# A change to a kernel

A Trainium2 kernel in Tile. Each change is traced through the code before it is run; then its result is given, and at the end why.

## The inputs

From the reference program:

~~~python
kernel_name = 'mk_adaln_d2_jaxref_r4_88abc0'
~~~

The reference program's inputs, by name, type and shape:

~~~text
L0_attn_hidden_states: float32 [16, 512, 256]
L0_attn_Wq: float32 [256, 256]
L0_attn_Wk: float32 [256, 256]
L0_attn_Wv: float32 [256, 256]
L0_attn_Wlr: float32 [32, 256]
L0_attn_Wg: float32 [256, 256]
L0_attn_Wo: float32 [256, 256]
L0_attn_cq: float32 [256, 4]
L0_attn_ck: float32 [256, 4]
L0_attn_cv: float32 [256, 4]
L0_attn_W_in_init: float32 [1, 4, 16, 16]
L0_attn_W_out_init: float32 [1, 4, 16, 16]
L0_attn_ln_g: float32 [16]
L0_attn_ln_b: float32 [16]
L0_ffn_U1: float32 [256, 64]
L0_ffn_V1: float32 [64, 1024]
L0_ffn_b1: float32 [1024]
L0_ffn_U2: float32 [1024, 64]
L0_ffn_V2: float32 [64, 256]
L0_ffn_b2: float32 [256]
L0_c: float32 [16, 256]
L0_wmod: float32 [256, 1536]
L1_attn_w_attn: float32 [768, 256]
L1_attn_w_proj: float32 [256, 256]
L1_ffn_W_r: float32 [256, 256]
L1_ffn_W_k: float32 [256, 256]
L1_ffn_W_v: float32 [256, 256]
L1_ffn_mu_r: float32 [256]
L1_ffn_mu_k: float32 [256]
L1_c: float32 [16, 256]
L1_wmod: float32 [256, 1536]
~~~

## The kernel

This version passes the check below. Parts that the changes do not touch are left out, as marked.

~~~python
import math
from contextlib import ExitStack
import numpy as np
import concourse.bass as bass
import concourse.tile as tile
from concourse import mybir
from concourse._compat import with_exitstack
F32 = mybir.dt.float32
BF16 = mybir.dt.bfloat16
AF = mybir.ActivationFunctionType
ALU = mybir.AluOpType
AX = mybir.AxisListType
PSUM = bass.MemoryType.PSUM
P = 128
B, T, C = 16, 512, 256
H, D, R = 16, 16, 4
CH = 16
TB = 64
HB = 8
NR = HB // 2
NH = B // HB
NU = NH * (T // TB)
PT = 32
NPC = TB // PT
CPP = PT // CH
WIN, NGLOB = 64, 4
assert TB == WIN
NS = 4
NPART = 3
F, RANK = 1024, 64
EPS = 1e-5
FAR = -(2.0**100)
STEPS = dict(recur=7, prepare=12, mlp=9, later=31)
def fast_weights_constants():
    first = (np.arange(CH) != 0).astype(np.float32)
    both = np.zeros((P, P + CH), np.float32)
    both[:, :P] = np.eye(P, dtype=np.float32)
    both[:, P:] = first[None, :]
    return both
def attention_masks():
    q = np.tile(np.arange(WIN), 2)[:, None]
    seen = []
    for first, second in ((True, False), (False, True), (False, False)):
        for odd in range(2):
            j = (np.arange(2 * WIN)[None, :] + WIN * (1 - odd)) % (2 * WIN)
            inner = (j > q) & (j <= q + WIN)
            if first:
                inner = inner & (j >= WIN)
            if second:
                inner = inner | (j < NGLOB)
            seen.append(inner)
    m = np.concatenate([*seen, *(s.T for s in seen)], 1)
    return np.ascontiguousarray(np.where(m, 0.0, FAR).astype(np.float32))
def parity_scales():
    ch = np.arange(P)
    even = (ch // D) % 2 == 0
    s = 1.0 / math.sqrt(D)
    group, slot = ch // 32, ch % 32
    part = slot // NS < NPART
    sel = -((slot[:, None] % NS == np.arange(NS)[None, :]) & part[:, None]).astype(np.float32)
    k2, pair, _ = np.unravel_index(np.arange(32), (2, 4, NGLOB))
    selg = np.stack(
        [(group[:, None] == pair) & (slot[:, None] % NS == 2 * k2 + e) & part[:, None] for e in range(2)], 1
    ).astype(np.float32)
    ones_g = np.tile(np.arange(8)[None, :] == (4 * k2 + pair)[:, None], (NR, 1))
    parts = [
        np.stack([even * s, ~even * s, even, ~even], 1),
        group[:, None] == np.arange(4)[None, :],
        sel,
        -selg.reshape(P, -1),
        ones_g,
    ]
    return np.ascontiguousarray(np.concatenate([p.astype(np.float32) for p in parts], 1))
@with_exitstack
def adaln_blocks(ctx: ExitStack, tc: tile.TileContext, a: dict, out: bass.AP):
    nc = tc.nc
    mul, add, sub = ALU.mult, ALU.add, ALU.subtract
    const = ctx.enter_context(tc.tile_pool(name="const", bufs=1))
    dram = ctx.enter_context(tc.tile_pool(name="dram", bufs=1, space=bass.MemoryType.DRAM))
    ps_w = ctx.enter_context(tc.tile_pool(name="ps_w", bufs=1, space=PSUM))
    ps = ctx.enter_context(tc.tile_pool(name="ps", bufs=3, space=PSUM))
    ps_a = ctx.enter_context(tc.tile_pool(name="ps_a", bufs=4, space=PSUM))
    nc.scalar.preload_act_table_set("natural_log_exp_and_others")
    def ctile(shape, name):
        return const.tile(shape, F32, tag=name, name=name)
    def bank(name):
        return ps.tile([P, 512], F32, tag="bank", name=name)
    def abank(name):
        return ps_a.tile([P, 512], F32, tag="abank", name=name)
    RING = dict(a=3, b=3, c=6, d=2)
    def t2k(stream, name, shape=None):
        return work.tile(shape or [P, 512], F32, tag=f"t2k_{stream}", name=name, bufs=RING[stream])
    def t4k(stream, name, shape):
        return work.tile(shape, F32, tag=f"t4k_{stream}", name=name, bufs=dict(b=1, c=2)[stream])
    blocks = ctile([P, P + CH], "blocks")
    nc.sync.dma_start(blocks, a["blocks"])
    ident = blocks[:, :P]
    within = const.tile([P, R * D, CH], BF16, tag="within", name="within")
    nc.vector.tensor_copy(within, blocks[:, P:].unsqueeze(1).to_broadcast([P, R * D, CH]))
    within = within.rearrange("p x t -> p (x t)")
    def weight(name, rows, cols):
        t = ctile([P, rows // P, cols], f"w_{name}")
        nc.sync.dma_start(t, a[name].rearrange("(k p) m -> p k m", p=P))
        return t
    def plain(name, shape):
        t = ctile(shape, f"c_{name}")
        nc.sync.dma_start(t, a[name])
        return t
    w_qkv = [weight(n, C, C) for n in ("WqT", "WkT", "WvT")]
    conv_w = []
    for n in ("cq", "ck", "cv"):
        t = ctile([P, 2, 4], f"w_{n}")
        nc.sync.dma_start(t, a[n].rearrange("(k p) j -> p k j", p=P))
        nc.vector.tensor_scalar(t[:, :, 3:4], t[:, :, 3:4], 1.0, None, add)
        conv_w.append(t)
    w_lr = weight("WlrT", C, 2 * H)
    w_g = weight("WgT", C, C)
    w_o = weight("WoT", C, C)
# ... lines 119 to 130 left out
    bias2 = const.tile([NPART, C], BF16, tag="bias2", name="bias2")
# ... lines 132 to 143 left out
    ones_bf = const.tile([NPART, P], BF16, tag="ones_bf", name="ones_bf")
    nc.vector.memset(ones_bf, 1.0)
    sel_bf = const.tile([P, NS + 64], BF16, tag="sel_bf", name="sel_bf")
    nc.vector.tensor_copy(sel_bf, marks[:, 8 : 72 + NS])
    sel, selg = sel_bf[:, :NS], sel_bf[:, NS:].rearrange("p (n k) -> p n k", n=2)
    masks = const.tile([P, 12, P], BF16, tag="masks", name="masks")
    ident_bf = const.tile([P, P], BF16, tag="ident_bf", name="ident_bf")
# ... lines 151 to 154 left out
    def inverse_root(x):
        nc.scalar.activation(x, x, AF.Ln)
        nc.scalar.activation(x, x, AF.Exp, scale=-0.5)
    def log_sigmoid_tail(src, tmp):
        nc.scalar.activation(tmp, src, AF.Abs)
        nc.scalar.activation(tmp, tmp, AF.Exp, scale=-1.0)
        nc.scalar.activation(tmp, tmp, AF.Ln, bias=1.0)
    def in_parts(engine, parts, x, rest):
        for n in range(NPART):
            engine.tensor_copy(parts[n], x)
            if n < NPART - 1:
                engine.tensor_tensor(rest, x, parts[n], sub)
                x = rest
    def run(burst, after):
        with tc.high_priority():
            for k, args in enumerate(burst):
                ins = nc.scalar.activation(*args[0], **args[1])
                for dep in after if k == 0 else ():
                    tc.add_manual_dep(
                        ins.ins,
                        dep.ins.name,
                        mybir.DependencyInfo(mybir.DependencyClass.Sync, mybir.DependencyReason.DATA),
                        reason="one load of the table",
                    )
                if k > 0:
                    tc.keep_in_program_order(ins)
            back = nc.scalar.preload_act_table_set("natural_log_exp_and_others")
            tc.keep_in_program_order(back)
    def sigmoid(src, tmp):
        log_sigmoid_tail(src, tmp)
        nc.vector.scalar_tensor_tensor(tmp, src, 0.0, tmp, ALU.min, sub)
        nc.scalar.activation(tmp, tmp, AF.Exp)
    gates = dram.tile([4, B, C], F32, tag="gates", name="gates")
    mods = []
    with tc.tile_pool(name="mod", bufs=1) as mp:
        masks_f = mp.tile([P, 12, P], F32, tag="masks_f", name="masks_f")
        nc.sync.dma_start(masks_f, a["masks"].rearrange("p (n k) -> p n k", n=12))
        nc.vector.tensor_copy(masks, masks_f)
        b2_row = mp.tile([1, C], F32, tag="b2_row", name="b2_row")
        nc.sync.dma_start(b2_row, a["V2b"][RANK:])
        b2_parts = mp.tile([1, NPART, C], BF16, tag="b2_parts", name="b2_parts")
# ... lines 196 to 198 left out
        wp = mp.tile([P, 2, C], F32, tag="wp", name="wp")
        nc.sync.dma_start(wp, a["w_projT"].rearrange("(k p) m -> p k m", p=P))
        for par in range(2):
            nc.vector.tensor_scalar(w_proj[:, :, par, :], wp, parity[:, 2 + par : 3 + par], None, mul)
        for layer in range(2):
            cT = mp.tile([P, 2, B], F32, tag="cT", name=f"cT{layer}")
            nc.sync.dma_start(cT, a[f"c{layer}T"].rearrange("(k p) b -> p k b", p=P))
            sig = mp.tile([P, 2, B], F32, tag="sig", name=f"sig{layer}")
            sigmoid(cT, sig)
            nc.vector.tensor_tensor(cT, cT, sig, mul)
            wm = mp.tile([P, 2, 6 * C], F32, tag="wm", name=f"wm{layer}")
            nc.sync.dma_start(wm, a[f"wmod{layer}"].rearrange("(k p) m -> p k m", p=P))
            m = ctile([P, 4, 2, B], f"mod{layer}")
            pm = bank(f"pm{layer}")
            for n, part in enumerate((0, 1, 3, 4)):
                for half in range(2):
                    dst = pm[:, (2 * n + half) * B : (2 * n + half + 1) * B]
# ... lines 216 to 221 left out
            for n in (1, 3):
                nc.vector.tensor_scalar(m[:, n], m[:, n], 1.0, None, add)
            mods.append(m)
            pg = bank(f"pg{layer}")
            for n, part in enumerate((2, 5)):
                for k in range(2):
                    nc.tensor.matmul(
# ... lines 229 to 234 left out
            mag = mp.tile([B, 2 * C], F32, tag="mag", name=f"mag{layer}")
            nc.scalar.activation(mag, pg[:B, :], AF.Abs)
            nc.vector.tensor_scalar(mag, mag, 0.25, None, ALU.max)
            sgn = mp.tile([B, 2 * C], F32, tag="sgn", name=f"sgn{layer}")
            nc.vector.tensor_scalar(sgn, pg[:B, :], 0.0, 2.0, ALU.is_ge, mul)
            nc.vector.scalar_tensor_tensor(mag, sgn, -1.0, mag, add, mul)
            if layer == 1:
                nc.vector.tensor_scalar(mag[:, C:], mag[:, C:], 0.5, None, mul)
            nc.sync.dma_start(
                gates[2 * layer : 2 * layer + 2].rearrange("n b c -> b n c"),
                mag.rearrange("b (n c) -> b n c", n=2),
            )
    tails = ctile([P, 6, B, 3], "tails")
    kglob = ctile([P, B, 48], "kglob")
    nc.gpsimd.memset(kglob, 0.0)
    vglob = [ctile([P, 2, C], f"vglob{half}") for half in range(NH)]
    for v in vglob:
        nc.gpsimd.memset(v, 0.0)
    maxima = [const.tile([P, P], BF16, tag=f"maxima{n}", name=f"maxima{n}") for n in range(2)]
    for m in maxima:
        nc.gpsimd.memset(m, 0.0)
    hlast = ctile([P, 2, B, 1], "hlast")
    spilled = {}
    def spill(name, shape):
        spilled[name] = dram.tile(shape, F32, tag=name, name=name)
        return spilled[name]
    stage = ctx.enter_context(tc.tile_pool(name="stage", bufs=2))
    work = ctx.enter_context(tc.tile_pool(name="work", bufs=2))
    rec = ctx.enter_context(tc.tile_pool(name="rec", bufs=2))
    def hidden(stream, name, cols=TB):
        t = work.tile([P, 2 * HB * (TB + 1)], F32, tag=f"hT_{stream}", name=name, bufs=1)
        return t[:, : 2 * HB * cols].rearrange("p (k b t) -> p k b t", k=2, b=HB)
    def pair(t, k, r):
        return t[:, k, 2 * r : 2 * r + 2, :].rearrange("p e t -> p (e t)")
    def norm_T(x, layer, which, b0, tag, hT):
        m = mods[layer]
        mv = work.tile([P, NR, 2], F32, tag="mv", name=f"mv_{tag}")
        for r in range(NR):
            st = work.tile([P, 6], F32, tag="st", name=f"st_{tag}_{r}", bufs=4)
            nc.vector.bn_stats(st, x[:, r, :])
            nc.vector.bn_aggr(mv[:, r, :], st)
        rs = work.tile([P, NR], F32, tag="rs", name=f"rs_{tag}")
        nc.gpsimd.tensor_scalar(rs, mv[:, :, 1], EPS, None, add)
        nc.gpsimd.tensor_tensor(rs, rs, mhalf.to_broadcast([P, NR]), ALU.pow)
        off = work.tile([P, NR], F32, tag="off", name=f"off_{tag}")
        nc.vector.scalar_tensor_tensor(off, mv[:, :, 0], -1.0, rs, mul, mul)
        for r2 in range(NR // 2):
            pt = bank(f"pt_{tag}_{r2}")
            for n in range(2):
                r = 2 * r2 + n
                xn = work.tile([P, C], F32, tag="xn", name=f"xn_{tag}_{r}", bufs=2)
                nc.scalar.activation(xn, x[:, r, :], AF.Identity, scale=rs[:, r : r + 1], bias=off[:, r : r + 1])
                for k in range(2):
                    nc.tensor.transpose(pt[:, (2 * n + k) * P : (2 * n + k + 1) * P], xn[:, k * P : (k + 1) * P], ident)
            for n in range(2):
                for k in range(2):
                    for e in range(2):
                        b = 4 * r2 + 2 * n + e
                        col = (2 * n + k) * P + e * TB
                        nc.scalar.activation(
                            hT[:, k, b, :],
                            pt[:, col : col + TB],
                            AF.Identity,
                            scale=m[:, 2 * which + 1, k, b0 + b : b0 + b + 1],
                            bias=m[:, 2 * which, k, b0 + b : b0 + b + 1],
                        )
            yield
    def load_gate(stream, n, b, tag):
        gt = work.tile([P, 2, C], F32, tag=f"gate_{stream}", name=f"gate_{tag}", bufs=dict(b=1, c=2)[stream])
        src = gates[n, b : b + 4, :].rearrange("(r e) c -> e r c", e=2)
        for e in range(2):
            nc.sync.dma_start(gt[e * TB : (e + 1) * TB], src[e].partition_broadcast(TB))
        return gt.rearrange("p b c -> p (b c)")
    def gated_residual(stream, x, b2, po, gt, tag):
        up = t2k(stream, f"up_{tag}")
        nc.vector.tensor_tensor(up, po, gt, mul)
        xs = x[:, 2 * b2 : 2 * b2 + 2, :].rearrange("p b c -> p (b c)")
        nc.gpsimd.tensor_tensor(xs, xs, up, add)
    def place(u):
        return u % NH, u // NH
    def rows(src, u, e):
        half, tb = place(u)
        src = src[half * HB : (half + 1) * HB, tb * TB : (tb + 1) * TB, :]
        return src.rearrange("(r e) t c -> e t r c", e=2)[e]
    def load_x(u, name, tag, bufs):
        x = stage.tile([P, NR, C], F32, tag=tag, name=name, bufs=bufs)
        for e in range(2):
            nc.sync.dma_start(x[e * TB : (e + 1) * TB], rows(a["x"], u, e))
        return x
    def prepare(u):
        half, tb = place(u)
        b0 = half * HB
        bs = slice(b0, b0 + HB)
        for pc in range(NPC):
            for n in "qkvo":
                spill(f"{n}{u}_{pc}", [HB, H, D, PT])
            spill(f"lr{u}_{pc}", [HB, H, 2, PT])
        x = load_x(u, f"xa{u}", "xa", 1)
        hT = hidden("a", f"hTa{u}")
        yield from norm_T(x, 0, 0, b0, f"a{u}", hT)
        hf = [hT[:, k].rearrange("p b t -> p (b t)") for k in range(2)]
        pp = bank(f"plr{u}")
        for k in range(2):
            nc.tensor.matmul(pp[: 2 * H, :], lhsT=w_lr[:, k, :], rhs=hf[k], start=k == 0, stop=k == 1)
        lrT = t2k("a", f"lrT{u}", [P, HB, TB])[: 2 * H]
        nc.scalar.copy(lrT.rearrange("p b t -> p (b t)"), pp[: 2 * H, :])
        for pc in range(NPC):
            nc.sync.dma_start(
                spilled[f"lr{u}_{pc}"].rearrange("b h j t -> (h j) b t"),
                lrT[:, :, pc * PT : (pc + 1) * PT],
            )
        for n in range(3):
            ys, convs = [], []
            for k2 in range(2):
# ... lines 349 to 351 left out
                for k in range(2):
# ... lines 353 to 358 left out
                    )
                ppb = pp.rearrange("p (b t) -> p b t", b=HB)
                xp = work.tile([P, HB, TB + 3], F32, tag="xp", name=f"xp{tag}", bufs=2)
                if tb == 0:
                    nc.gpsimd.memset(xp[:, :, 0:3], 0.0)
                else:
                    nc.gpsimd.tensor_copy(xp[:, :, 0:3], tg)
                nc.scalar.copy(xp[:, :, 3:], ppb)
                if tb < T // TB - 1:
                    nc.gpsimd.tensor_copy(tg, xp[:, :, TB:])
                nc.scalar.activation(ppb, ppb, AF.Copy, scale=conv_w[n][:, k2, 3:4])
                for j in range(3):
                    ins = nc.vector.scalar_tensor_tensor(
                        ppb, xp[:, :, j : j + TB], conv_w[n][:, k2, j : j + 1], ppb, mul, add
                    )
                ys.append((t2k("a", f"y{tag}", [P, HB, TB]), ppb))
                convs.append(ins)
                yield
            run([((y, ppb, AF.Silu), {}) for y, ppb in ys], convs)
            for k2, (y, _) in enumerate(ys):
                for pc in range(NPC):
                    nc.sync.dma_start(
                        spilled[f"{'qkv'[n]}{u}_{pc}"][:, k2 * H // 2 : (k2 + 1) * H // 2].rearrange(
# ... lines 382 to 385 left out
            yield
        gT = spill(f"gT{u}", [P, 2, HB * TB])
        for k2 in range(2):
            pp = bank(f"pgate{u}_{k2}")
# ... lines 390 to 396 left out
    XW = R * D
    fw = ps_w.tile([P, 512], F32, tag="fw", name="fw")
    def fast(half):
        t = fw[:, 4 * half * XW : 4 * (half + 1) * XW]
        part = lambda n, m: t[:, n * XW : (n + m) * XW].rearrange("p (r d) -> p r d", d=D)
        at = [XW]
        def some(n):
            at[0] += n
            return t[:, at[0] - n : at[0]]
        sums = dict(mx_k=some(R), mx_v=some(2 * R), sm_k=some(R), sm_v=some(2 * R), hid=some(2 * CH))
        assert at[0] <= 2 * XW
        return dict(w_in=part(0, 1), w_out=part(2, 1), w_outs=part(2, 2), **sums)
    fws = [fast(half) for half in range(NH)]
    w_init = t2k("c", "w_init")[:, : 2 * XW].rearrange("p (n x) -> p n x", n=2)
    for b in range(HB):
        nc.sync.dma_start(w_init[b * H : (b + 1) * H], a["W_init"].rearrange("n (h x) -> h n x", h=H))
    for f in fws:
        for n, name in enumerate(("w_in", "w_out")):
            nc.vector.tensor_copy(f[name], w_init[:, n, :].rearrange("p (r d) -> p r d", d=D))
    def small(half, name, n):
        return rec.tile([P, n], F32, tag=f"s{n}_{half}", name=name, bufs={XW: 5, 2 * XW: 3}.get(n, 5))
    def big(half, name):
        return rec.tile([P, R * D * CH], F32, tag="prod", name=name, bufs=5)
    def scores(half, engine, tok, w, dst, tag):
        pr = big(half, f"sc_{tag}").rearrange("p (r t d) -> p r t d", r=R, t=CH)
        every = [P, R, CH, D]
        engine.tensor_tensor(pr, tok.unsqueeze(1).to_broadcast(every), w.unsqueeze(2).to_broadcast(every), mul)
        nc.vector.tensor_reduce(dst, pr, AX.X, add)
    def outer(half, engine, hid, tok, tag):
        pr = big(half, f"pd_{tag}").rearrange("p (r d t) -> p r d t", r=R, d=D)
        every = [P, R, D, CH]
        engine.tensor_tensor(pr, hid.unsqueeze(2).to_broadcast(every), tok.unsqueeze(1).to_broadcast(every), mul)
        return pr
    def exp_tokens(half, s, n, mx, tag):
        nc.vector.tensor_reduce(mx, s, AX.X, ALU.max)
        e = small(half, f"e_{tag}", n * CH).rearrange("p (r t) -> p r t", t=CH)
        nc.vector.tensor_tensor(e, s, mx.unsqueeze(2).to_broadcast([P, n, CH]), sub)
        nc.scalar.activation(e, e, AF.Exp, scale=1.0 / math.sqrt(D))
        return e
    def over_tokens(half, e, n, rate, sm):
        nc.vector.tensor_reduce(sm, e, AX.X, add)
        nc.vector.reciprocal(sm, sm)
        nc.vector.scalar_tensor_tensor(e, e, rate, sm.unsqueeze(2).to_broadcast([P, n, CH]), mul, mul)
        return e
    def over_d(t):
        return t.unsqueeze(1).to_broadcast([P, D, PT])
    def sum_d(t, x, tag):
        nc.vector.tensor_reduce(t, x.rearrange("p d t -> p t d"), AX.X, add)
    def load_piece(u, pc):
        half = place(u)[0]
        tag = f"{u}_{pc}"
        s = {}
        for n in "kvq":
            s[n] = rec.tile([P, D, PT], F32, tag=f"dt_{n}_{half}", name=f"dt_{n}{tag}", bufs=1)
            nc.sync.dma_start(s[n], spilled[f"{n}{u}_{pc}"].rearrange("b h d t -> (b h) d t"))
        lr = rec.tile([P, 2, PT], F32, tag=f"lr_{half}", name=f"lr{tag}", bufs=1)
        nc.sync.dma_start(lr, spilled[f"lr{u}_{pc}"].rearrange("b h j t -> (b h) j t"))
        nc.scalar.activation(lr, lr, AF.Copy, bias=0.001)
        tmp = small(half, f"lrt{tag}", 2 * PT).rearrange("p (j t) -> p j t", j=2)
        log_sigmoid_tail(lr, tmp)
        nc.vector.scalar_tensor_tensor(lr, lr, 0.0, tmp, ALU.max, add)
        s["lr"] = lr
        s["sum"] = small(half, f"qs{tag}", PT)
        for n in "kq":
            sq = big(half, f"sq_{n}{tag}")[:, : D * PT].rearrange("p (d t) -> p d t", d=D)
            nc.scalar.activation(sq, s[n], AF.Square)
            ss = small(half, f"ss_{n}{tag}", PT)
            sum_d(ss, sq, tag)
            inverse_root(ss)
            nc.gpsimd.tensor_tensor(s[n], s[n], over_d(ss), mul)
        return s
    def recur(u, pc, c, s):
        half = place(u)[0]
# ... lines 470 to 474 left out
        tok = rec.tile([P, 3, CH, D], F32, tag=f"tok_{half}", name=f"tok{tag}", bufs=1)
        for n, x in enumerate((k_dt, q_dt, v_dt)):
            nc.scalar.copy(tok[:, n], x.rearrange("p d t -> p t d"))
        k, q, v = (tok[:, n] for n in range(3))
# ... lines 479 to 482 left out
        p_out = exp_tokens(half, sc[:, :, :CH], R, f["mx_k"], f"k{tag}")
        mx = f["hid"]
        nc.vector.tensor_reduce(mx, sc.rearrange("p r t -> p t r"), AX.X, ALU.max)
        hid = small(half, f"hid{tag}", R * 2 * CH).rearrange("p (r t) -> p r t", r=R)
        every = [P, R, 2 * CH]
        nc.vector.tensor_tensor(hid, sc, mx.unsqueeze(1).to_broadcast(every), sub)
        nc.scalar.activation(hid, hid, AF.Exp)
        yield
# ... lines 491 to 505 left out
        def total(pr, name):
            t = small(half, f"{name}{tag}", XW).rearrange("p (r d) -> p r d", r=R)
            nc.vector.tensor_reduce(t, pr, AX.X, add)
            return t
        sv = small(half, f"sv{tag}", 2 * XW).rearrange("p (r t) -> p r t", t=CH)
        nc.vector.tensor_tensor(w_outs[:, R:], total(d_out, "do1"), w_outs[:, :R], add)
# ... lines 512 to 530 left out
        nc.gpsimd.tensor_tensor(q_dt, po[:, 0], po[:, 1], add)
    def finish_piece(u, pc, s):
        half = place(u)[0]
        tag = f"{u}_{pc}"
        o = s["q"]
        nc.scalar.activation(s["sum"], s["sum"], AF.Square, scale=math.sqrt(EPS))
        mean = small(half, f"om{tag}", PT)
        sum_d(mean, o, tag)
        nc.scalar.activation(mean, mean, AF.Copy, scale=1.0 / D)
        nc.gpsimd.tensor_tensor(o, o, over_d(mean), sub)
        sq = big(half, f"osq{tag}")[:, : D * PT].rearrange("p (d t) -> p d t", d=D)
        nc.scalar.activation(sq, o, AF.Square)
        var = small(half, f"ov{tag}", PT)
        sum_d(var, sq, tag)
        nc.vector.scalar_tensor_tensor(var, var, 1.0 / D, s["sum"], mul, add)
        inverse_root(var)
        nc.gpsimd.tensor_tensor(o, o, over_d(var), mul)
        nc.sync.dma_start(spilled[f"o{tag}"].rearrange("b h d t -> (b h) d t"), o)
    def finish_fast_weights(u, x):
        b0 = place(u)[0] * HB
        gT = [t2k("b", f"gT{u}_{k2}") for k2 in range(2)]
        for k2 in range(2):
            nc.sync.dma_start(gT[k2], spilled[f"gT{u}"][:, k2])
        oT = t4k("b", f"oT{u}", [P, 2, HB, TB])
        for pc in range(NPC):
            for k2 in range(2):
                nc.sync.dma_start(
                    oT[:, k2, :, pc * PT : (pc + 1) * PT],
                    spilled[f"o{u}_{pc}"][:, k2 * H // 2 : (k2 + 1) * H // 2].rearrange("b h d t -> (h d) b t"),
                )
        of = oT.rearrange("p k b t -> p (k b t)")
        nc.scalar.activation(of, of, AF.Identity, scale=ln_g, bias=ln_b)
        for k2 in range(2):
            ok = oT[:, k2].rearrange("p b t -> p (b t)")
            nc.gpsimd.tensor_tensor(ok, ok, gT[k2], mul)
        yield
        for b2 in range(2):
            gt = load_gate("b", 0, b0 + 4 * b2, f"a{u}_{b2}")
            po = bank(f"pwo{u}_{b2}")
            for n in range(2):
                for k in range(2):
                    nc.tensor.matmul(
                        po[:, n * C : (n + 1) * C],
                        lhsT=pair(oT, k, 2 * b2 + n),
                        rhs=w_o[:, k, :],
                        start=k == 0,
                        stop=k == 1,
                    )
            gated_residual("b", x, b2, po, gt, f"a{u}_{b2}")
            yield
    def low_rank_ffn(i, x):
        b0 = place(i)[0] * HB
        hT = hidden("b", f"hTb{i}")
        yield from norm_T(x, 0, 1, b0, f"b{i}", hT)
        pp = bank(f"pP{i}")
        for k in range(2):
            nc.tensor.matmul(pp, lhsT=w_u1[:, k].rearrange("p n m -> p (n m)"), rhs=hT[:, k].rearrange("p b t -> p (b t)"), start=k == 0, stop=k == 1)
        pT = t2k("b", f"PT{i}")
        evac = nc.scalar.copy(pT, pp)
        yield
        pq = bank(f"pQ{i}")
        burst, zs = [], []
        with tc.high_priority():
            for f in range(F // P):
                rows = slice(RANK * (f % 2), RANK * (f % 2 + 1))
                ph = abank(f"ph{i}_{f}")
                nc.tensor.matmul(ph, lhsT=w_v1[rows, f // 2, :], rhs=pT[rows], start=True, stop=True)
                z = work.tile([P, 512], F32, tag="z", name=f"z{i}_{f}", bufs=3)
                burst.append(((z, ph, AF.Gelu_apprx_tanh), dict(bias=b1[:, f : f + 1])))
                zs.append(z)
        run(burst, [evac])
        for f in range(F // P):
            rows = slice(RANK * (f % 2), RANK * (f % 2 + 1))
            nc.tensor.matmul(
                pq[rows], lhsT=w_u2[:, f, :], rhs=zs[f], start=f < 2, stop=f >= F // P - 2, skip_group_check=True
            )
        yield
        b2_rows = bias2.unsqueeze(1).to_broadcast([NPART, 2, C])
        qT = t2k("b", f"QT{i}")
        nc.scalar.copy(qT, pq)
        for b2 in range(2):
            gt = load_gate("b", 1, b0 + 4 * b2, f"b{i}_{b2}")
            po = bank(f"pv2{i}_{b2}")
            nc.tensor.matmul(
                po, lhsT=ones_bf, rhs=b2_rows, start=True, stop=False, skip_group_check=True
            )
            for n in range(2):
                r = 2 * b2 + n
                dst = po[:, n * C : (n + 1) * C]
                nc.tensor.matmul(
                    dst,
                    lhsT=qT[:, r * P : (r + 1) * P],
                    rhs=w_v2,
                    start=False,
                    stop=True,
                    skip_group_check=True,
                )
            gated_residual("b", x, b2, po, gt, f"b{i}_{b2}")
            yield
    def window_attention(i, x):
        half, tb = place(i)
        b0 = half * HB
        bs = slice(b0, b0 + HB)
        far, last = tb > 1, tb == T // TB - 1
        hT = hidden("c", f"hTc{i}")
        yield from norm_T(x, 1, 0, b0, f"c{i}", hT)
        hf = [hT[:, k].rearrange("p b t -> p (b t)") for k in range(2)]
        keys = stage.tile([P, 2, NR, 4, WIN], F32, tag="keys", name=f"keys{i}", bufs=1)
        own, before = keys[:, :, :, 0:4:3], keys[:, :, :, 1:3]
        values = stage.tile([P, NR, 2, C], F32, tag="values", name=f"values{i}", bufs=1)
        v_own = [values[e * WIN : (e + 1) * WIN, :, e, :] for e in range(2)]
        v_before = [values[(1 - e) * WIN : (2 - e) * WIN, :, e, :] for e in range(2)]
        if tb == 0:
            for t in (before, *v_before):
                nc.gpsimd.memset(t, 0.0)
        else:
            nc.sync.dma_start(
                before.rearrange("p k r e t -> p (k r) (e t)"),
                spilled[f"keys{i - NH}"].rearrange("p k r e t -> p (k r) (e t)"),
            )
            for e in range(2):
                nc.sync.dma_start(v_before[e], spilled[f"values{i - NH}"][e])
        qs = stage.tile([P, 2, HB, 2, WIN], F32, tag="qs", name=f"qs{i}", bufs=1)
        for k2 in range(2):
# ... lines 655 to 659 left out
            for par in range(2):
                nc.scalar.activation(
                    qs[:, k2, :, par, :],
                    pp.rearrange("p (b t) -> p b t", b=HB),
                    AF.Copy,
                    scale=parity[:, par : par + 1],
                )
            pp = bank(f"pk{i}_{k2}")
            for k in range(2):
                nc.tensor.matmul(
                    pp, lhsT=w_attn[:, k, C + k2 * P : C + (k2 + 1) * P], rhs=hf[k], start=k == 0, stop=k == 1
                )
            nc.scalar.copy(own[:, k2], pp.rearrange("p (r e t) -> p r e t", r=NR, e=2))
            if tb == 0:
                every = [P, NR, 4, NGLOB]
                kg = kglob[:, bs, 32 * k2 : 32 * k2 + 16].rearrange("p (r e) (j g) -> p r e j g", e=2, j=4)
                for e in range(2):
# ... lines 677 to 682 left out
            yield
        for b2 in range(NR // 2):
            pv = bank(f"pvv{i}_{b2}")
            for n in range(2):
                for k in range(2):
                    nc.tensor.matmul(
                        pv[:, n * C : (n + 1) * C],
                        lhsT=pair(hT, k, 2 * b2 + n),
                        rhs=w_attn[:, k, 2 * C :],
                        start=k == 0,
                        stop=k == 1,
                    )
            for e in range(2):
                nc.scalar.copy(
                    v_own[e][:, 2 * b2 : 2 * b2 + 2, :],
                    pv[e * WIN : (e + 1) * WIN].rearrange("p (r c) -> p r c", r=2),
                )
        if not last:
            kept = spill(f"keys{i}", [P, 2, NR, 2, WIN])
            for e in range(2):
                nc.sync.dma_start(kept[:, :, :, e].rearrange("p k r t -> p (k r) t"), own[:, :, :, e].rearrange("p k r t -> p (k r) t"))
            kept = spill(f"values{i}", [2, WIN, NR, C])
            for e in range(2):
                nc.sync.dma_start(kept[e], v_own[e])
        if tb == 0:
            vg = spill(f"vglob{half}", [NR, 32, 2, C])
            nc.sync.dma_start(vg.rearrange("r k e c -> (r k) e c"), vglob[half])
            for e in range(2):
# ... lines 711 to 718 left out
        def window(r, k2, e):
            return keys[:, k2, r, 2 * e : 2 * e + 2].rearrange("p s t -> p (s t)")
        def add_mask(dst, query_first):
            at = 2 * min(tb, 2) + (0 if query_first else 6)
            m = masks[:, at : at + 2].unsqueeze(1).to_broadcast([P, 2, 2, P])
            nc.tensor.matmul(dst, lhsT=ident_bf, rhs=m, start=False, stop=True, skip_group_check=True)
        def mm(dst, lhsT, rhs, start=False):
            nc.tensor.matmul(dst, lhsT=lhsT, rhs=rhs, start=start, stop=False, skip_group_check=True)
        slots = [(s, s // 2, s % 2) for s in range(NS)]
        for b2 in range(NR // 2):
            gt = load_gate("c", 2, b0 + 4 * b2, f"c{i}_{b2}")
            outs = []
            for n in range(2):
                r = 2 * b2 + n
                tag = f"{i}_{r}"
                q = lambda k2, e: qs[:, k2, 2 * r + e].rearrange("p h t -> p (h t)")
                sc = [abank(f"sc{tag}_{j}") for j in range(4)]
                for s, k2, e in slots:
# ... lines 737 to 739 left out
                mx = work.tile([P, 4, NS], F32, tag="mx", name=f"mx{tag}", bufs=2)
                for j in range(4):
                    add_mask(sc[j], True)
                    nc.vector.tensor_reduce(
                        mx[:, j], sc[j].rearrange("p (s k) -> p s k", s=NS), AX.X, ALU.max
                    )
                if far:
                    sg = bank(f"sg{tag}")
                    for s, k2, e in slots:
                        mm(sg[:, 16 * s : 16 * (s + 1)], q(k2, e), kglob[:, b0 + 2 * r + e, 32 * k2 : 32 * k2 + 16], s == 0)
                    mg = work.tile([P, 16], F32, tag="mg", name=f"mg{tag}", bufs=2)
                    nc.vector.tensor_reduce(
                        mg, sg[:, :64].rearrange("p (x g) -> p x g", g=NGLOB), AX.X, ALU.max
                    )
                    nc.vector.tensor_tensor(mx, mx, mg.rearrange("p (s j) -> p j s", s=NS), ALU.max)
                parts = maxima[r % 2].rearrange("p (j x) -> p j x", j=4)
                rest = work.tile([P, 4, NS], F32, tag="rest", name=f"rest{tag}", bufs=2)
                in_parts(nc.gpsimd, [parts[:, :, NS * n : NS * (n + 1)] for n in range(NPART)], mx, rest)
                yield
                pt = bank(f"pmx{tag}")
                nc.tensor.matmul(pt[:, :P], lhsT=maxima[r % 2], rhs=ident_bf, start=True, stop=True)
                mxT = work.tile([P, P], BF16, tag="mxT", name=f"mxT{tag}", bufs=1)
# ... lines 762 to 773 left out
                for j in range(4):
                    add_mask(st[j], False)
                    pT.append(t2k("c", f"pT{tag}_{j}"))
                    nc.scalar.activation(pT[j], st[j], AF.Exp)
                py, pz = abank(f"py{tag}"), abank(f"pz{tag}")
                if far:
                    rg = slice(32 * r, 32 * (r + 1))
                    tg = bank(f"tg{tag}")
                    for s, k2, e in slots:
                        mm(tg[rg, e * P : (e + 1) * P], kglob[:, b0 + 2 * r + e, 16 * k2 : 16 * k2 + 32], q(k2, e), s == 0)
                    for e in range(2):
                        mm(tg[rg, e * P : (e + 1) * P], selg[:, e], mxT)
                    pg = work.tile([P, 2 * P], F32, tag="pg", name=f"pg{tag}", bufs=1)
# ... lines 787 to 805 left out
                for s, k2, e in slots:
                    for j in range(4):
                        cols = slice(k2 * P + 32 * j, k2 * P + 32 * (j + 1))
                        mm(
                            py[32 * j : 32 * (j + 1), s * P : (s + 1) * P],
                            values[:, r, e, cols],
                            pT[j][:, s * P : (s + 1) * P],
                            s == 0 and not far,
                        )
                for s, k2, e in slots:
                    for j in range(4):
                        mm(
                            pz[32 * j : 32 * (j + 1), s * P : (s + 1) * P],
                            ones,
                            pT[j][:, s * P : (s + 1) * P],
                            s == 0 and not far,
                        )
                yield
                rs = t2k("c", f"rs{tag}")
                nc.scalar.activation(rs, pz, AF.Ln)
                nc.scalar.activation(rs, rs, AF.Exp, scale=-1.0)
                yT = t2k("c", f"yT{tag}", [P, 2, 2, 2, WIN])
                halves = lambda t: t.rearrange("p (k e h t) -> p k e h t", k=2, e=2, h=2)
                for k2 in range(2):
                    nc.vector.tensor_tensor(
                        yT[:, k2].rearrange("p h e t -> p e h t"), halves(py)[:, k2], halves(rs)[:, k2], mul
                    )
                outs.append(yT)
                yield
            po = bank(f"pproj{i}_{b2}")
            for n, yT in enumerate(outs):
                for k2 in range(2):
                    for par in range(2):
                        nc.tensor.matmul(
                            po[:, n * C : (n + 1) * C],
                            lhsT=yT[:, k2, par].rearrange("p e t -> p (e t)"),
                            rhs=w_proj[:, k2, par, :],
                            start=k2 == 0 and par == 0,
                            stop=k2 == 1 and par == 1,
                        )
            gated_residual("c", x, b2, po, gt, f"c{i}_{b2}")
            yield
    def channel_mix(i, x):
        half, tb = place(i)
        b0 = half * HB
        bs = slice(b0, b0 + HB)
        hp = hidden("d", f"hp{i}", TB + 1)
        yield from norm_T(x, 1, 1, b0, f"d{i}", hp[:, :, :, 1:])
        for k in range(2):
            if tb == 0:
                nc.gpsimd.memset(hp[:, k, :, 0:1], 0.0)
            else:
                nc.gpsimd.tensor_copy(hp[:, k, :, 0:1], hlast[:, k, bs, :])
        if tb < T // TB - 1:
            for k in range(2):
                nc.gpsimd.tensor_copy(hlast[:, k, bs, :], hp[:, k, :, TB:])
        mixed = []
        for n in range(2):
            mx = t4k("c", f"mix{n}_{i}", [P, 2, HB, TB])
            for k in range(2):
                nc.scalar.activation(mx[:, k], hp[:, k, :, :TB], AF.Copy, scale=mu1[:, n, k : k + 1])
                nc.vector.scalar_tensor_tensor(mx[:, k], hp[:, k, :, 1:], mu[:, n, k : k + 1], mx[:, k], mul, add)
            mixed.append(mx)
            yield
        xr, xk = mixed
        ka = hidden("d", f"ka{i}")
        for k2 in range(2):
            pk = bank(f"pka{i}_{k2}")
            for k in range(2):
                nc.tensor.matmul(
                    pk,
                    lhsT=w_k[:, k, k2 * P : (k2 + 1) * P],
                    rhs=xk[:, k].rearrange("p b t -> p (b t)"),
                    start=k == 0,
                    stop=k == 1,
                )
            kf = ka[:, k2].rearrange("p b t -> p (b t)")
            nc.scalar.activation(kf, pk, AF.Relu)
            nc.gpsimd.tensor_tensor(kf, kf, kf, mul)
        yield
        sgs, prs, after = [], [], []
        for b2 in range(2):
            pr = bank(f"pr{i}_{b2}")
            for n in range(2):
                for k in range(2):
                    ins = nc.tensor.matmul(
                        pr[:, n * C : (n + 1) * C],
                        lhsT=pair(xr, k, 2 * b2 + n),
                        rhs=w_r[:, k, :],
                        start=k == 0,
                        stop=k == 1,
                    )
            sgs.append(t2k("d", f"sg{i}_{b2}"))
            prs.append(pr)
            after.append(ins)
        run([((sg, pr, AF.Tanh), dict(scale=0.5)) for sg, pr in zip(sgs, prs)], after)
        yield
        for b2, sg in enumerate(sgs):
            gt = load_gate("c", 3, b0 + 4 * b2, f"d{i}_{b2}")
            pv = bank(f"pkv{i}_{b2}")
            for n in range(2):
                for k in range(2):
                    nc.tensor.matmul(
                        pv[:, n * C : (n + 1) * C],
                        lhsT=pair(ka, k, 2 * b2 + n),
                        rhs=w_v[:, k, :],
                        start=k == 0,
                        stop=k == 1,
                    )
            nc.vector.scalar_tensor_tensor(sg, sg, 1.0, pv, add, mul)
            nc.gpsimd.tensor_tensor(sg, sg, gt, mul)
            xs = x[:, 2 * b2 : 2 * b2 + 2, :].rearrange("p b c -> p (b c)")
            nc.gpsimd.tensor_tensor(xs, xs, sg, add)
            yield
        for e in range(2):
            nc.sync.dma_start(rows(out, i, e), x[e * TB : (e + 1) * TB])
    def chain(half):
        for u in range(half, NU, NH):
            for m in range(NPC):
                piece = load_piece(u, m)
                for c in range(CPP):
                    yield from recur(u, m, c, piece)
                    if c == CPP - 1:
                        finish_piece(u, m, piece)
                    yield
    chains = [chain(half) for half in range(NH)]
    rows_x = {}
    def mlp(u):
        x = rows_x[u] = load_x(u, f"x{u}", "x", 2)
        yield from finish_fast_weights(u, x)
        yield from low_rank_ffn(u, x)
    def later(u):
        x = rows_x.pop(u)
        yield from window_attention(u, x)
        yield from channel_mix(u, x)
    def weave(streams):
        done = [0] * len(streams)
        left = set(range(len(streams)))
        while left:
            s = min(left, key=lambda s: ((done[s] + 0.5) / streams[s][0], s))
            steps, stream = streams[s]
            done[s] += 1
            if next(stream, left) is left or (stream in chains and done[s] == steps):
                left.discard(s)
    for _ in prepare(0):
        pass
    for h in range(NU + 3):
        streams = [(2 * STEPS["recur"], chains[v % NH]) for v in (h, h - 1) if 0 <= v < NU]
        us = [u for u in ((1, 2) if h == 0 else (h + 2,)) if u < NU]
        if us:
            streams.append((len(us) * STEPS["prepare"], (s for u in us for s in prepare(u))))
        for f, u in ((mlp, h - 2), (later, h - 3)):
            if 0 <= u < NU:
                streams.append((STEPS[f.__name__], f(u)))
        weave(streams)
def kernel(**inputs):
    import concourse.bacc as _bacc
    from concourse.bass_utils import run_bass_kernel_spmd as _run
    I = {k: np.asarray(v) for k, v in inputs.items()}
    cont = np.ascontiguousarray
    arrays = {
        "x": cont(I["L0_attn_hidden_states"]),
        "blocks": fast_weights_constants(),
        "masks": attention_masks(),
        "parity": parity_scales(),
        "WqT": cont(I["L0_attn_Wq"].T),
        "WkT": cont(I["L0_attn_Wk"].T),
        "WvT": cont(I["L0_attn_Wv"].T),
        "WlrT": cont(I["L0_attn_Wlr"].T),
        "WgT": cont(I["L0_attn_Wg"].T),
        "WoT": cont(I["L0_attn_Wo"].T),
        "cq": cont(I["L0_attn_cq"]),
        "ck": cont(I["L0_attn_ck"]),
        "cv": cont(I["L0_attn_cv"]),
        "W_init": cont(
            np.stack([I[f"L0_attn_W_{n}_init"][0].transpose(1, 0, 2).reshape(-1) for n in ("in", "out")])
        ),
        "ln_g": cont(np.tile(I["L0_attn_ln_g"], P // D)[:, None]),
        "ln_b": cont(np.tile(I["L0_attn_ln_b"], P // D)[:, None]),
        "U1": cont(I["L0_ffn_U1"]),
        "V1": cont(I["L0_ffn_V1"]),
        "b1": cont(I["L0_ffn_b1"].reshape(F // P, P).T),
        "U2": cont(I["L0_ffn_U2"]),
        "V2b": cont(np.concatenate([I["L0_ffn_V2"], I["L0_ffn_b2"][None, :]], 0)),
        "c0T": cont(I["L0_c"].T),
        "wmod0": cont(I["L0_wmod"]),
        "w_attnT": cont(I["L1_attn_w_attn"].T),
        "w_projT": cont(I["L1_attn_w_proj"].T),
        "W_rT": cont(I["L1_ffn_W_r"].T),
        "W_kT": cont(I["L1_ffn_W_k"].T),
        "W_vT": cont(I["L1_ffn_W_v"].T),
        "mu": cont(np.stack([I["L1_ffn_mu_r"], I["L1_ffn_mu_k"]]).reshape(2, 2, P).transpose(2, 0, 1)),
        "c1T": cont(I["L1_c"].T),
        "wmod1": cont(I["L1_wmod"]),
    }
    nc = _bacc.Bacc("TRN2", target_bir_lowering=False, num_devices=1)
    aps = {
        n: nc.dram_tensor(f"in_{n}_dram", v.shape, mybir.dt.from_np(v.dtype), kind="ExternalInput").ap()
        for n, v in arrays.items()
    }
    out = nc.dram_tensor("out_dram", (B, T, C), F32, kind="ExternalOutput").ap()
    with tile.TileContext(nc) as tc:
        adaln_blocks(tc, aps, out)
    r = _run(nc, [{f"in_{n}_dram": v for n, v in arrays.items()}], core_ids=[0])
    return r.results[0]["out_dram"]
~~~

## The check

Each version is built for the chip and then run in the instruction-level simulator with its race detector on. The run must end, and the outputs must be finite and agree with the reference within bounds. A version can fail by a data race, a semaphore race, a deadlock, NaN or inf, wrong values, a read of memory that it has not written, or a refusal by the build. The simulator fills memory that was never written with NaN and refuses most reads of bytes that still belong to an earlier tile. Tile gives a tile its slot at its first write; tiles of one tag take their slots in the order in which the code first writes them, while other ready work may be reordered; a deadlock over slots is found when the kernel is built.

## Change 1, to the kernel above

~~~diff
--- before.py
+++ after.py
@@ -30,7 +30,7 @@
 F, RANK = 1024, 64
 EPS = 1e-5
 FAR = -(2.0**100)
-STEPS = dict(recur=7, prepare=12, mlp=9, later=31)
+RECUR = 7
 def fast_weights_constants():
     first = (np.arange(CH) != 0).astype(np.float32)
     both = np.zeros((P, P + CH), np.float32)
@@ -91,7 +91,7 @@
     def t2k(stream, name, shape=None):
         return work.tile(shape or [P, 512], F32, tag=f"t2k_{stream}", name=name, bufs=RING[stream])
     def t4k(stream, name, shape):
-        return work.tile(shape, F32, tag=f"t4k_{stream}", name=name, bufs=dict(b=1, c=2)[stream])
+        return work.tile(shape, F32, tag=f"t4k_{stream}", name=name, bufs=1)
     blocks = ctile([P, P + CH], "blocks")
     nc.sync.dma_start(blocks, a["blocks"])
     ident = blocks[:, :P]
@@ -300,7 +300,7 @@
                         )
             yield
     def load_gate(stream, n, b, tag):
-        gt = work.tile([P, 2, C], F32, tag=f"gate_{stream}", name=f"gate_{tag}", bufs=dict(b=1, c=2)[stream])
+        gt = work.tile([P, 2, C], F32, tag=f"gate_{stream}", name=f"gate_{tag}", bufs=dict(b=1, c=1, d=1)[stream])
         src = gates[n, b : b + 4, :].rearrange("(r e) c -> e r c", e=2)
         for e in range(2):
             nc.sync.dma_start(gt[e * TB : (e + 1) * TB], src[e].partition_broadcast(TB))
@@ -859,16 +859,15 @@
         if tb < T // TB - 1:
             for k in range(2):
                 nc.gpsimd.tensor_copy(hlast[:, k, bs, :], hp[:, k, :, TB:])
-        mixed = []
-        for n in range(2):
-            mx = t4k("c", f"mix{n}_{i}", [P, 2, HB, TB])
+        def mixture(n):
+            mx = t4k("d", f"mix{n}_{i}", [P, 2, HB, TB])
             for k in range(2):
                 nc.scalar.activation(mx[:, k], hp[:, k, :, :TB], AF.Copy, scale=mu1[:, n, k : k + 1])
                 nc.vector.scalar_tensor_tensor(mx[:, k], hp[:, k, :, 1:], mu[:, n, k : k + 1], mx[:, k], mul, add)
-            mixed.append(mx)
-            yield
-        xr, xk = mixed
-        ka = hidden("d", f"ka{i}")
+            return mx
+        xk = mixture(1)
+        yield
+        pks = []
         for k2 in range(2):
             pk = bank(f"pka{i}_{k2}")
             for k in range(2):
@@ -879,8 +878,12 @@
                     start=k == 0,
                     stop=k == 1,
                 )
+            pks.append(pk)
+        xr = mixture(0)
+        ka = hidden("d", f"ka{i}")
+        for k2 in range(2):
             kf = ka[:, k2].rearrange("p b t -> p (b t)")
-            nc.scalar.activation(kf, pk, AF.Relu)
+            nc.scalar.activation(kf, pks[k2], AF.Relu)
             nc.gpsimd.tensor_tensor(kf, kf, kf, mul)
         yield
         sgs, prs, after = [], [], []
@@ -901,7 +904,7 @@
         run([((sg, pr, AF.Tanh), dict(scale=0.5)) for sg, pr in zip(sgs, prs)], after)
         yield
         for b2, sg in enumerate(sgs):
-            gt = load_gate("c", 3, b0 + 4 * b2, f"d{i}_{b2}")
+            gt = load_gate("d", 3, b0 + 4 * b2, f"d{i}_{b2}")
             pv = bank(f"pkv{i}_{b2}")
             for n in range(2):
                 for k in range(2):
@@ -919,45 +922,38 @@
             yield
         for e in range(2):
             nc.sync.dma_start(rows(out, i, e), x[e * TB : (e + 1) * TB])
-    def chain(half):
-        for u in range(half, NU, NH):
-            for m in range(NPC):
-                piece = load_piece(u, m)
-                for c in range(CPP):
-                    yield from recur(u, m, c, piece)
-                    if c == CPP - 1:
-                        finish_piece(u, m, piece)
-                    yield
-    chains = [chain(half) for half in range(NH)]
+    def chain(u):
+        for m in range(NPC):
+            piece = load_piece(u, m)
+            for c in range(CPP):
+                yield from recur(u, m, c, piece)
+                if c == CPP - 1:
+                    finish_piece(u, m, piece)
+                yield
     rows_x = {}
     def mlp(u):
-        x = rows_x[u] = load_x(u, f"x{u}", "x", 2)
+        x = rows_x[u] = load_x(u, f"x{u}", "x", 3)
         yield from finish_fast_weights(u, x)
         yield from low_rank_ffn(u, x)
-    def later(u):
-        x = rows_x.pop(u)
-        yield from window_attention(u, x)
-        yield from channel_mix(u, x)
-    def weave(streams):
-        done = [0] * len(streams)
-        left = set(range(len(streams)))
-        while left:
-            s = min(left, key=lambda s: ((done[s] + 0.5) / streams[s][0], s))
-            steps, stream = streams[s]
-            done[s] += 1
-            if next(stream, left) is left or (stream in chains and done[s] == steps):
-                left.discard(s)
-    for _ in prepare(0):
-        pass
-    for h in range(NU + 3):
-        streams = [(2 * STEPS["recur"], chains[v % NH]) for v in (h, h - 1) if 0 <= v < NU]
-        us = [u for u in ((1, 2) if h == 0 else (h + 2,)) if u < NU]
-        if us:
-            streams.append((len(us) * STEPS["prepare"], (s for u in us for s in prepare(u))))
-        for f, u in ((mlp, h - 2), (later, h - 3)):
-            if 0 <= u < NU:
-                streams.append((STEPS[f.__name__], f(u)))
-        weave(streams)
+    def attend(u):
+        yield from window_attention(u, rows_x[u])
+    def mix(u):
+        yield from channel_mix(u, rows_x.pop(u))
+    def timetable(u):
+        yield prepare, 12, *((u - 2, u - 1) if u > 2 else (0.5 * u - 0.5, 0.5 * u))
+        yield chain, 4 * RECUR, u, u + 2
+        yield mlp, 10, u + 2, u + 3
+        yield attend, 24, u + 3, u + 4
+        yield mix, 8, u + 4, u + 4.6
+    steps = []
+    for u in range(NU):
+        for n, (f, count, start, end) in enumerate(timetable(u)):
+            stream = f(u)
+            steps += [(start + (end - start) * (k + 0.5) / count, n, k == count - 1, stream) for k in range(count)]
+    for _, _, last, stream in sorted(steps, key=lambda s: s[:2]):
+        next(stream, None)
+        if last:
+            assert next(stream, steps) is steps
 def kernel(**inputs):
     import concourse.bacc as _bacc
     from concourse.bass_utils import run_bass_kernel_spmd as _run
~~~

### Trace

1. The hunks, in order.
- `STEPS` becomes `RECUR = 7`.
- `t4k`: every tag gets `bufs=1`; tag `t4k_c` (2 slots) goes, `t4k_d` (1 slot) comes.
- `load_gate`: `gate_c` drops from 2 slots to 1; new tag `gate_d`, 1 slot.
- `channel_mix`: `mixture(n)` on `t4k_d`; `xk` first, both `pka` banks are filled, then `xr`, then `ka` (tag `hT_d`) with the Relu reads of `pks`.
- `channel_mix` loads its gate on `"d"`.
- `chain(u)` per unit; tag `x` goes from 2 to 3 slots; `later` splits into `attend` and `mix`; `weave` becomes a sorted timetable with an assertion on each stream's last step.

2. SBUF, bytes per partition. `t4k_c` 2 × 4096 becomes `t4k_d` 4096: −4096. `gate_c` 2 × 2048 becomes `gate_c` 2048 + `gate_d` 2048: 0. `x` is [P, 4, 256] fp32 = 4096, one more slot: +4096. Net zero, provided no left-out line uses `t4k("c")`.

3. Does the assertion hold? After `count` calls one more `next` must exhaust the stream, so yields ≤ count.
- `mlp`: `finish_fast_weights` 1 + 2 = 3; `low_rank_ffn` 2 (`norm_T`, NR // 2) + 1 + 1 + 2 = 6; total 9 ≤ 10.
- `mix`: 2 + 1 + 1 + 1 + 2 = 7 ≤ 8.
- `prepare`: 2 + 3 × (2 + 1) = 11 printed, against 12.
- `attend`: 2 + 2 (k2) + 4 × 3 + 2 = 18 printed. The old `later` = 31, less the old `channel_mix` 2 + 2 + 1 + 1 + 2 = 8, leaves 23 ≤ 24. The five beyond 18 sit in left-out lines.
- `chain`: the old weave gave a chain 14 steps in each of two rounds per unit, 28 for NPC × CPP = 4 chunks; 4 × 7 = 28. The 28th call ends on the last `yield`, the extra one exhausts it.

Part of the yields of `recur` and `window_attention` are left out; the printed counts fit. Sorting on `s[:2]` never compares generators.

4. Trace order of producers and consumers. `prepare(0)` spans −0.5..0, `prepare(1)` 0..0.5, `prepare(2)` 0.5..1, `prepare(3)` 1..2, `prepare(15)` 13..14; each ends before `chain(u)` starts at u. The last step of `chain(u)` is at u + 2 − 1/28, before `mlp(u)` reads `o{u}_{pc}` at u + 2.05 and before `chain(u + 2)` touches the same `fws[half]` at u + 2 + 1/28. `attend(u)` reads `spilled[f"keys{i - NH}"]`, written two rounds earlier. `mix(u)` starts at u + 4 + 0.0375, after the last `attend(u)` step at u + 4 − 1/48. `hlast[:, k, bs]` is written by `mix(u − 2)`. Every read is traced after its write.

5. Tag `x`, 3 slots. `x{u}` lives from u + 2.05 to the store at about u + 4.56. At time 4.3, `x0`, `x1`, `x2` are live: three. `x3` is written at 5.05 and takes the slot that `x0` left at 4.56. The last, `x15`, at 17.05 follows `x12`, stored at 16.56. Three slots suffice.

6. `gate_c` with one slot: `gt` of b2 = 0 is read by `gated_residual("c", ...)` before the b2 = 1 `load_gate` is traced, and only `attend` uses the tag now. `gate_d` has the same form inside one step. The second DMA waits for a reader that does not depend on it.

7. Stream `c` rings: `mix(u)` now runs beside `attend(u + 1)`. The printed `channel_mix` uses `t2k("d")`, `t4k("d")`, `hidden("d")` and `gate_d`, none shared with attention. `norm_T` tags are shared: `mv`, `st` are finished in the first step; `rs` and `off` (2 slots) are read across one yield. Positions within a round: `attend` steps 0, 1 at 0.0208, 0.0625; `mix` at 0.0375, 0.1125; `prepare` at 0.0417, 0.125; `mlp` reaches `norm_T` at step 3, 0.35.

8. So the first writes of tag `rs` in a round run c (0.0208), d (0.0375), a (0.0417). `rs_a` is the third tile and needs a slot that `rs_c` or `rs_d` holds. The last reader of `rs_c` is the r2 = 1 `nc.scalar.activation(xn, x[:, r, :], ..., scale=rs[:, r : r + 1], bias=off...)`, traced at 0.0625, after `rs_a`. This first occurs in round 4, with `attend(1)`, `mix(0)`, `prepare(6)`. Does that reader depend on `rs_a`?

9. Tag `xn` has `bufs=2` and its tiles are first written in code order. Round 4: `xn_c1_0`, `xn_c1_1` (0.0208), `xn_d0_0`, `xn_d0_1` (0.0375), `xn_a6_0`, `xn_a6_1` (0.0417), `xn_c1_2`, `xn_c1_3` (0.0625), `xn_d0_2`, `xn_d0_3` (0.1125). The write of `xn_c1_2` therefore comes after the write of `xn_a6_0`. That write reads `rs_a6` and `off_a6`. `rs_a6` has no slot until `rs_c1` or `rs_d0` is released. `rs_c1` is released after `xn_c1_3`, `rs_d0` after `xn_d0_3`, and both follow `xn_a6_0` in tag order. The cycle closes: `rs_a6` → slot → `xn_c1_2` → tag order → `xn_a6_0` → `rs_a6`. Tag `off` forms the same cycle.

10. Check of the count against the old code. There, `later` ran the c and d norms one after the other, and `mlp` reached its norm at 3.5/9 = 0.39, so at the round's start only c and a held `rs`: two tiles in two slots. The new `mix` stream adds the third. One doubt: tag `rs` is `work.tile([P, NR], F32, tag="rs")` with the pool's `bufs=2`, and `mix` step 1 at 0.6 × 1.5/8 = 0.1125 is right. `prepare` step 0 runs the spills, `load_x` and `norm_T` up to its first yield at 0.5/12 = 0.0417, which lies between 0.0375 and 0.0625. The overlap holds for rounds 4 to 13.

11. The rewritten `channel_mix`. `xr` takes the one `t4k_d` slot after the four `pka` matmuls read `xk`; they need two of the three `bank` slots. `ka` takes the `hT_d` slot after `mixture(0)` reads `hp`; the Relus then free the banks. Order: matmuls, `xr`, `ka`; all inside one step, no back edge. `xr = mixture(0)`, `xk = mixture(1)` keep the old `xr, xk = mixed` mapping. `xk` of the next unit waits for the `pr` matmuls, traced earlier. The engines and operands are those of the old lines.

12. Tag `bank`, 3 slots, across yields: `pq` is held from step 6 (0.65, first write) to step 7 (0.75) of `mlp`; the `prs` are consumed by `run` before the yield. `prepare` holds a `pp` across a yield until its `run`. Those lines are partly left out, so the total is not formed; `mix` ends by 0.5625.

13. Weighing. Space is unchanged, the step counts fit as printed, and the data order holds. The three-way overlap of `norm_T` on the two-slot tags `rs` and `off`, together with the write order of tag `xn`, gives a slot cycle from round 4 on every schedule. The forecast is a deadlock found when the kernel is built; an assertion on unseen yields or a space refusal ranks below it.

Verdict before the run: it deadlocks (chance of passing: 7 in 100).

### Result

The version deadlocked.

~~~text
DeadlockException: Deadlock detected!
Tile gate_d0_1_4656 (needed by I-4657, InstDMACopy from kernel.py::306) is waiting for a slot of tag 'gate_d' of pool 'work' (bufs=1); all of that tag's slots are held by gate_d0_0_4518.
Tile x3_5493 (needed by I-5494, InstDMACopy from kernel.py::322) is waiting for a slot of tag 'x' of pool 'stage' (bufs=3); all of that tag's slots are held by x0_1756, x1_2536, x2_3974.
Tile xa7_5454 (needed by I-5455, InstDMACopy from kernel.py::322) is waiting for a slot of tag 'xa' of pool 'stage' (bufs=1); all of that tag's slots are held by xa6_3935.
Tile keys2_5525 (needed by I-5527, InstDMACopy from kernel.py::647) is waiting for a slot of tag 'keys' of pool 'stage' (bufs=1); all of that tag's slots are held by keys1_4006.
Tile xp6_1_0_4589 (needed by I-4590, InstTensorCopy from kernel.py::365) is waiting for a slot of tag 'xp' of pool 'work' (bufs=2); all of that tag's slots are held by xp6_0_0_4195, xp6_0_1_4326.
Tile gate_a2_1_4256 (needed by I-4257, InstDMACopy from kernel.py::306) is waiting for a slot of tag 'gate_b' of pool 'work' (bufs=1); all of that tag's slots are held by gate_a2_0_4092.
Tile values2_5526 (needed by I-5528, InstDMACopy from kernel.py::652) is waiting for a slot of tag 'values' of pool 'stage' (bufs=1); all of that tag's slots are held by values1_4007.
Tile gate_c1_1_4742 (needed by I-4743, InstDMACopy from kernel.py::306) is waiting for a slot of tag 'gate_c' of pool 'work' (bufs=1); all of that tag's slots are held by gate_c1_0_4204.
Tile rs_a6_3952 (needed by I-3953, InstTensorScalarPtr from kernel.py::277) is waiting for a slot of tag 'rs' of pool 'work' (bufs=2); all of that tag's slots are held by rs_c1_3771, rs_d0_3903.
Tile oT3_5500 (needed by I-5501, InstDMACopy from kernel.py::557) is waiting for a slot of tag 't4k_b' of pool 'work' (bufs=1); all of that tag's slots are held by oT2_3981.
[cut]
~~~

## Trying a fix

Steps 8 and 9 found this fault: in the message `rs_a6_3952` waits while `rs_c1_3771` and `rs_d0_3903` hold both `rs` slots. The repair supplies a third slot for each of `rs` and `off`, which share that lifetime; the stream split and timetable stay.

~~~diff
--- before.py
+++ after.py
@@ -274,8 +274,8 @@
             nc.vector.bn_stats(st, x[:, r, :])
             nc.vector.bn_aggr(mv[:, r, :], st)
-        rs = work.tile([P, NR], F32, tag="rs", name=f"rs_{tag}")
+        rs = work.tile([P, NR], F32, tag="rs", name=f"rs_{tag}", bufs=3)
         nc.gpsimd.tensor_scalar(rs, mv[:, :, 1], EPS, None, add)
         nc.gpsimd.tensor_tensor(rs, rs, mhalf.to_broadcast([P, NR]), ALU.pow)
-        off = work.tile([P, NR], F32, tag="off", name=f"off_{tag}")
+        off = work.tile([P, NR], F32, tag="off", name=f"off_{tag}", bufs=3)
         nc.vector.scalar_tensor_tensor(off, mv[:, :, 0], -1.0, rs, mul, mul)
         for r2 in range(NR // 2):
~~~

Streams c, d and a then hold one slot each; b reaches its norm at 0.35, after their last reads at 0.125. Two slots of 16 bytes, before padding, are added. The remaining risk is tag `bank`: at 0.3375 `mix` wants two `pr` banks while `prepare` likely holds two until its Silu burst at 0.375. The first Silu is not kept in program order, so it can free one. Left-out lines could hide more; a pass is likelier. Chance of passing: 68 in 100.

The patched version passed the check.

The run confirms that third slots for `rs` and `off` cure the fault for the check, and that the feared shortage of `bank`, which rested on left-out lines, did not stop this build; the patched version was not run on a chip. The patch gives up two small slots and no overlap. The hunk for `off` was not tested alone. Tags per stream in `norm_T` would be another place to mend, so a third slot was not the only possible repair.

## Why change 1 failed

Tile's rule decides: a slot is given at a tile's first write, and tiles of one tag are first written in the order of the code, so a later tile of `xn` cannot overtake an earlier one that lacks its scale. Before the change, `later` ran the c and d norms in sequence, and the two slots of each tag were enough at the start of a round.

On a chip. The build stops while the instructions are being ordered, so no program exists and nothing reaches a chip.

The trace in hindsight. Steps 8 and 9 decided it and hold. Step 3 rested on left-out lines: 23 for `attend` came from the old weight 31, which the old `weave` did not enforce, and "five beyond 18" was a guess. The patched version keeps those counts and gets past the assertion. Step 12 left the `bank` total unformed; the patched version shows no slot cycle there, nor on `x` or the gates of steps 5 and 6. Step 9's claim about `off` follows from the code, but no run tested it alone.

To carry over. When a change lets more generator streams run side by side, count for each tag that the streams share how many tiles are live across a `yield` and compare with `bufs`. If the count exceeds it, check whether the last readers of all the holders must wait for work that needs the newcomer, as they do here because they write a shared tag after the newcomer's reader does.
